# A change to a kernel

A Trainium2 kernel in raw Bass. Each change is traced through the code before it is run; then its result is given, and at the end why.

## The inputs

From the reference program:

~~~python
kernel_name = 'mk_seq_preln_d1_jaxref_r4_d07f15'
_drawn_inputs = setup_inputs
def setup_inputs(seed: int=0):
    np.random.seed(seed)
    _w = jnp.asarray
    def _L0_attn_setup():
        import jax, jax.numpy as jnp
        import numpy as np
        D_MODEL = 256
        NUM_HEADS = 16
        D_HEAD = 64
        N_CTX = 512
        BATCH = 2
        SEQ = 512
        NEG = 10000000000.0
        key = jax.random.key(seed)
        kx, kk, kq, kv, ko = jax.random.split(key, 5)
        s = 1.0 / np.sqrt(D_MODEL)
        x = jax.random.normal(kx, (BATCH, SEQ, D_MODEL), dtype=jnp.float32)
        W_K = jax.random.normal(kk, (NUM_HEADS, D_HEAD, D_MODEL), dtype=jnp.float32) * s
        W_Q = jax.random.normal(kq, (NUM_HEADS, D_HEAD, D_MODEL), dtype=jnp.float32) * s
        W_V = jax.random.normal(kv, (NUM_HEADS, D_HEAD, D_MODEL), dtype=jnp.float32) * s
        W_O = jax.random.normal(ko, (D_MODEL, D_HEAD * NUM_HEADS), dtype=jnp.float32) * s
        return {'x': x, 'W_K': W_K, 'W_Q': W_Q, 'W_V': W_V, 'W_O': W_O}
    _L0_attn_in = _L0_attn_setup()
    def _L0_ffn_setup():
        import jax, jax.numpy as jnp
        import numpy as np
        NUM_EXPERTS = 8
        TOP_K = 2
        D_MODEL = 256
        EXPERT_CAP = 128
        B, S = (4, 512)
        key = jax.random.key(seed)
        ks = jax.random.split(key, 4)
        scale = 1.0 / np.sqrt(D_MODEL)
        x = jax.random.normal(ks[0], (B, S, D_MODEL), dtype=jnp.float32)
        gate_w = jax.random.normal(ks[1], (D_MODEL, NUM_EXPERTS), dtype=jnp.float32) * scale
        w1 = jax.random.normal(ks[2], (NUM_EXPERTS, D_MODEL, EXPERT_CAP), dtype=jnp.float32) * scale
        b1 = jnp.zeros((NUM_EXPERTS, EXPERT_CAP), dtype=jnp.float32)
        w2 = jax.random.normal(ks[3], (NUM_EXPERTS, EXPERT_CAP, D_MODEL), dtype=jnp.float32) * (1.0 / np.sqrt(EXPERT_CAP))
        b2 = jnp.zeros((NUM_EXPERTS, D_MODEL), dtype=jnp.float32)
        return {'x': x, 'gate_w': gate_w, 'w1': w1, 'b1': b1, 'w2': w2, 'b2': b2}
    _L0_ffn_in = _L0_ffn_setup()
    _d = {'L0_attn_x': _L0_attn_in['x'], 'L0_attn_W_K': _L0_attn_in['W_K'], 'L0_attn_W_Q': _L0_attn_in['W_Q'], 'L0_attn_W_V': _L0_attn_in['W_V'], 'L0_attn_W_O': _L0_attn_in['W_O'], 'L0_ffn_gate_w': _L0_ffn_in['gate_w'], 'L0_ffn_w1': _L0_ffn_in['w1'], 'L0_ffn_b1': _L0_ffn_in['b1'], 'L0_ffn_w2': _L0_ffn_in['w2'], 'L0_ffn_b2': _L0_ffn_in['b2']}
    _x0 = _d['L0_attn_x']
    _d['L0_attn_x'] = jax.random.normal(jax.random.fold_in(jax.random.key(seed), 1), (8, 512, 256), dtype=_x0.dtype)
    del _x0
    return _d
def setup_inputs(seed=0):
    import zlib
    import numpy as np
    out = dict(_drawn_inputs(seed))
    spreads = {'L0_ffn_b1': (0.0, 0.1), 'L0_ffn_b2': (0.0, 0.1)}
    factors = {}
    for name, (base, spread) in spreads.items():
        noise = np.random.default_rng([zlib.crc32(name.encode()), seed]).standard_normal(out[name].shape)
        drawn = base * np.exp(spread * noise) if base else spread * noise
        out[name] = jnp.asarray(drawn.astype(out[name].dtype))
    for name, factor in factors.items():
        out[name] = (out[name] * factor).astype(out[name].dtype)
    return out
~~~

## The kernel

This version passes the check below. Parts that the changes do not touch are left out, as marked.

~~~python
from contextlib import ExitStack
import itertools
import concourse.bass as bass
from concourse import mybir
ALU = mybir.AluOpType
ACT = mybir.ActivationFunctionType
AX = mybir.AxisListType
F32 = mybir.dt.float32
F32R = mybir.dt.float32r
I32 = mybir.dt.int32
U32 = mybir.dt.uint32
P = 128
# ... lines 13 to 18 left out
def need(eng, sem, count):
    if count > 0:
        eng.wait_ge(sem, count)
def build_layer(nc, x, wq_t, wk_t, wv_t, wo_t, gate_w, w1, b1_t, w2, b2, out):
    NB, SEQ, D = x.shape
    F = wq_t.shape[1]
    NE, _, CAP = w1.shape
    DH = 64
    NH = F // DH
    NPAIR = NH // 2
    NT = SEQ // P
    NC = D // P
# ... lines 31 to 33 left out
    SW = P * NT * (NT + 1) // 2
    WSZ = NC * F
    NS = NSPARSE
# ... lines 37 to 40 left out
    PT_AT = {0: 0, 1: 512, 3: 896, 2: 1024}
# ... lines 42 to 85 left out
    GB = 2 * P
    REGION = NS * SEQ + GB
# ... lines 88 to 97 stand in the diff
        def bank(name):
            return ctx.enter_context(nc.psum_tensor(name, [P, BANK], F32))
        def sem(name):
            return ctx.enter_context(nc.semaphore(name))
# ... lines 102 to 108 stand in the diff
        s_sb = sb("s_sb", [P, 2, SW])
        pt_sb = sb("pt_sb", [P, 2, 2, SW])
# ... lines 111 to 116 left out
        bn_mv = sb("bn_mv", [P, NT, 2])
# ... lines 118 to 120 left out
        euler = sb("euler", [P, 1])
# ... lines 122 to 129 stand in the diff
        mv_moe = sb("mv_moe", [P, NT, 2])
# ... lines 131 to 134 left out
        before = sb("before", [P, NE, NE])
# ... lines 136 to 141 left out
        tok_w = sb("tok_w", [P, NB, NT])
        counts = sb("counts", [P, 33])
# ... lines 144 to 150 stand in the diff
            return w_part(i, part)[:, a * SEQ:(a + 1) * SEQ]
# ... lines 152 to 158 left out
        w1_both = w_split[:, 4 * WSZ:6 * WSZ].rearrange("p (r n) -> p r n", r=2)
        w2_both = w_split[:, 2 * WSZ:4 * WSZ].rearrange("p (r n) -> p r n", r=2)
# ... lines 161 to 166 stand in the diff
        b2_raw = spare[:, 768:768 + D]
        h_sb = [s_sb[:, r, 0:SEQ] for r in range(2)]
        h_sel = [pt_sb[:, 1, r, 0:SEQ] for r in range(2)]
        xmT = zT[:, :, 0:NC, :]
# ... lines 171 to 182 stand in the diff
                return spare
# ... lines 184 to 193 left out
        up_bank = [kq_bank, pt_bank[0]]
# ... lines 195 to 197 left out
        xgT_bank = sc_bank[0:2]
        hg_bank = [kq_bank[:, 0:GB], sc_bank[2][:, 0:GB]]
# ... lines 200 to 204 left out
        d_small = sem("d_small")
        d_w1, d_w2, d_b2, d_b2lo = sem("d_w1"), sem("d_w2"), sem("d_b2"), sem("d_b2lo")
        d_dup = sem("d_dup")
        d_out = sem("d_out")
# ... lines 209 to 215 left out
        sc_ready, sc_masked = sem("sc_ready"), sem("sc_masked")
        exp_done, inv_done, p_ready = sem("exp_done"), sem("inv_done"), sem("p_ready")
        pt_ready, pt_copied = sem("pt_ready"), sem("pt_copied")
# ... lines 219 to 223 left out
        d_scatter = sem("d_scatter")
        helper_step = sem("helper_step")
        tab_step = sem("tab_step")
        d_pad = sem("d_pad")
        gates_hi, gates_lo, pick_ready = sem("gates_hi"), sem("gates_lo"), sem("pick_ready")
        moe_w_hi, zero_set = sem("moe_w_hi"), sem("zero_set")
        w1_lo, w2_lo, b2_lo = sem("moe_w1_lo"), sem("moe_w2_lo"), sem("moe_b2_lo")
# ... lines 231 to 256 stand in the diff
            if unit[0:2] == ("mxt", NB - 1):
# ... lines 258 to 263 left out
        def x_tiles(b, t, n):
            return x_sb[:, (b * NT + t) * D:(b * NT + t + n) * D]
        block = ctx.enter_context(nc.Block())
        @block.sync
        def _(sp):
# ... lines 269 to 275 left out
            def duplicate(pair):
                sp.wait_ge(kq_lo, 2 * pair + 1)
                need(sp, d_dup, 32 * pair)
                for head, (src, dst) in enumerate(((0, 64), (64, 0))):
                    sp.dma_start(k_dup[dst:dst + 64, pair % 2, head, :, :].bitcast(F32),
                                 k_dup[src:src + 64, pair % 2, head, :, :].bitcast(F32)).then_inc(d_dup, 16)
            duplicate(0)
            sp.wait_ge(w_lo, 2)
            for c in range(2):
# ... lines 285 to 296 stand in the diff
            for a in range(NT):
                sp.dma_start(w1_raw[:, a, :].rearrange("p (e c h) -> p e c h", e=2, c=NC),
                             w1[2 * a:2 * a + 2].rearrange("e (c p) h -> p e c h", p=P)).then_inc(d_w1, 16)
# ... lines 300 to 311 stand in the diff
                sp.dma_start(w2_raw[:, a, :].rearrange("p (e d) -> p e d", e=2),
                             w2[2 * a:2 * a + 2].rearrange("e p d -> p e d")).then_inc(d_w2, 16)
# ... lines 314 to 357 stand in the diff
            pool.memset(minus_half[:, :], -0.5).then_inc(const_set, 1)
# ... lines 359 to 364 left out
            pool.affine_select(out=ident[:, :], in_=ident[:, :], compare_op=ALU.not_equal, fill=1.0,
                               base=0, pattern=[[-1, P]], channel_multiplier=1).then_inc(const_set, 1)
            pool.affine_select(out=mask[:, SEQ - P:SEQ], in_=mask[:, SEQ - P:SEQ], compare_op=ALU.is_ge,
# ... lines 368 to 373 stand in the diff
                pool.wait_ge(pool_step, b + 1)
                pool.tensor_tensor(rstd[:, :], var_eps[:, :], minus_half[:, :], ALU.pow).then_inc(rstd_ready, 1)
            def rsqrt_moe(b):
                pool.wait_ge(ln_moe_step, 2 * b + 2)
                pool.tensor_scalar(var_moe[:, :], mv_moe[:, :, 1], EPS, None, ALU.add).then_inc(moe_pool_step, 1)
# ... lines 379 to 381 left out
            def shift(b):
# ... lines 383 to 397 left out
            def scatter(r, sent):
# ... lines 399 to 405 stand in the diff
                    pool.wait_ge(moe_w_hi, a // 2 + 1)
                    pool.tensor_tensor(w_quarter(2, 1, a), w1_raw[:, a, :],
                                       w_quarter(2, 0, a).bitcast(F32), ALU.subtract).then_inc(w1_lo, 1)
            def w2_low(parts):
                for a in parts:
                    pool.wait_ge(moe_w_hi, a // 2 + 3)
                    pool.tensor_tensor(w_quarter(1, 1, a), w2_raw[:, a, :],
                                       w_quarter(1, 0, a).bitcast(F32), ALU.subtract).then_inc(w2_lo, 1)
# ... lines 414 to 416 left out
            for b in range(NB):
                for h in range(NH):
# ... lines 419 to 422 left out
                    if h == 6 and b == 0:
                        pool.iota(counts[:, 0:32].bitcast(I32), [[1, 32]], base=0, channel_multiplier=0)\
                            .then_inc(const_set, 1)
                        pool.iota(counts[:, 32:33].bitcast(I32), [[0, 1]], base=0, channel_multiplier=1)\
                            .then_inc(const_set, 1)
                    if h in SENT_IN and 0 <= b - 2 < NS:
                        scatter(b - 2, SENT_IN[h])
                    if h == 9 and b > 0:
                        rsqrt_moe(b - 1)
# ... lines 432 to 434 left out
                        w2_low(W2_LO_IN[h])
# ... lines 436 to 482 stand in the diff
                act.wait_ge(landed, count)
                act.activation(dst, src, ACT.Copy).then_inc(done, 1)
            def attention_weight_hi(i, count=16):
                weight_hi(w_raw[i], w_part(i, 0).rearrange("p (c f) -> p c f", c=2), d_w[i], count, w_hi)
            def xnt_hi(unit, bank=aux_bank):
                act.wait_ge(aux_ready, aux_at[unit] + 1)
                act.activation(unit_parts(unit)[:, 0, unit[2], :], bank[:, :], ACT.Copy).then_inc(xn_hi, 1)
            def take_unit(unit, bank=aux_bank):
                kind, b, n = unit
# ... lines 492 to 527 left out
            def z_part(pair):
                act.wait_ge(z_ready, pair + 1)
                need(act, aux_ready, z_used(pair % NPAIR, pair // NPAIR))
                act.activation(zT[:, 0, pair % HALF, :], z_bank[:, :], ACT.Copy).then_inc(z_hi, 1)
            def gate_exp(r):
                act.wait_ge(route_step, routed(r, HEAD))
# ... lines 534 to 540 stand in the diff
# ... lines 541 to 560 left out
            for b in range(NB):
                for h in range(NH):
# ... lines 563 to 591 left out
                    if head == 0:
                        for t in range(NT):
# ... lines 594 to 608 stand in the diff
                act.activation(hg_parts[j % 2][0], hg[j % 2], ACT.Copy).then_inc(hg_hi, 1)
            def use_gelu():
                act.activation(var_eps[:, 0:1], b1_sb[:, 0:1], ACT.Gelu)
            last_head, last_pair = NH * NB - 1, NPAIR * NB - 1
# ... lines 613 to 622 stand in the diff
                act.wait_ge(selT_made, m + 1)
                for t in range(NT):
                    act.activation(selT[m][32 * t:32 * t + 32, t * P:(t + 1) * P],
                                   selT_bank[32 * t:32 * t + 32, 0:P], ACT.Copy).then_inc(selT_ready, 1)
            def normalise_moe(t):
# ... lines 628 to 640 stand in the diff
                    selT_copy(0)
                if j in NORM_IN:
# ... lines 643 to 647 left out
            for m in range(ND):
                for e in range(NE):
# ... lines 650 to 656 stand in the diff
                    act.activation(h_hi[e % 2], h_sel[e % 2], ACT.Copy).then_inc(h_hi_ready, 1)
# ... lines 658 to 660 left out
        def _(dve):
# ... lines 662 to 689 left out
            def normalise(b):
# ... lines 691 to 697 stand in the diff
# ... lines 698 to 700 left out
# ... lines 701 to 707 stand in the diff
                parts, u = unit_parts(unit), unit[2]
                dve.wait_ge(xn_hi, split_at[unit] + 1)
                dve.tensor_tensor(parts[:, 1, u, :], bank[:, :], parts[:, 0, u, :].bitcast(F32),
                                  ALU.subtract).then_inc(aux_free, 1)
# ... lines 712 to 759 left out
                def link(ins):
                    step[0] += 1
                    ins.then_inc(route_step, 1)
                    dve.wait_ge(route_step, step[0])
# ... lines 764 to 795 left out
            def select(r, part=None):
# ... lines 797 to 812 left out
                else:
                    need(dve, selT_made, r - NS)
                    link(dve.tensor_scalar(sel_pad[:, :, 0:2 * NE].rearrange("p t (r e) -> p t r e", r=2),
                                           rank.unsqueeze(2).broadcast_to([P, NT, 2, NE]), 1.5, None, ALU.is_lt))
            def token_weights(r):
                link = linker(r, WEIGHTS)
                chosen = sel[:, :, :].bitcast(F32) if r < NS else sel_pad[:, :, 0:NE]
                link(dve.tensor_tensor(gate[:, :, :], gate[:, :, :], chosen, ALU.mult))
                link(dve.tensor_reduce(tok_w[:, r, :], gate[:, :, :], AX.X, ALU.add))
            def take_places(r):
                n = aux_at["places", r, 0]
                dve.wait_ge(aux_ready, n + 1)
                dve.tensor_tensor(logit[:, :, :], place_part[:, 0:NT, :], base[:, :].unsqueeze(1).broadcast_to(tile_bc),
                                  ALU.add).then_inc(route_step, 1)
                dve.wait_ge(route_step, routed(r, SELECT) + 1)
                dve.tensor_tensor(base[:, :], base[:, :], place_part[:, NT, :], ALU.add).then_inc(aux_free, 1)
            def slots(r):
                link = linker(r, SLOTS, 1)
                at = logit[:, :, :]
                dve.wait_ge(aux_free, aux_at["places", r, 0] + 1)
                link(dve.tensor_tensor(at, at, sel[:, :, :].bitcast(F32), ALU.mult))
# ... lines 834 to 840 stand in the diff
                dve.tensor_scalar(earlier[:, :], mask[:, SEQ - P:SEQ], 0.0, None, ALU.is_lt).then_inc(helper_step, 1)
                dve.tensor_scalar(ones[:, :], mask[:, 0:1], 0.0, None, ALU.is_equal).then_inc(helper_step, 1)
                dve.wait_ge(helper_step, 3)
# ... lines 844 to 850 stand in the diff
                    dve.wait_ge(tab_step, done[0])
                def room(at, *shape):
                    size = 1
                    for n in shape:
                        size *= n
                    space = spare[:, at:at + size]
                    return space if len(shape) == 1 else space.rearrange("p (a b) -> p a b", b=shape[1])
                expert, block_no, channel = counts[:, 0:NE], counts[:, 0:NBLK], counts[:, 32:33]
                most = NS * SEQ // GB
                number, limit, blocks, first, end = (room(32 * i, n) for i, n in
# ... lines 861 to 870 stand in the diff
                    link(dve.tensor_scalar(limit, counts[:, 0:most], float(GB), None, ALU.mult))
                    link(dve.tensor_tensor(over, number.unsqueeze(2).broadcast_to([P, NE, most]),
# ... lines 873 to 888 left out
                if part == 3:
                    link(dve.tensor_scalar(owner, owner, float(NE - 1), None, ALU.min))
                    link(dve.tensor_copy(tab_exp, owner))
                    link(dve.tensor_copy(tab_end, base[:, :]))
                    link(dve.tensor_scalar(hot[:, 0:1], channel, float(NE), None, ALU.subtract))
# ... lines 894 to 911 stand in the diff
# ... lines 912 to 922 left out
            for b in range(NB):
                for h in range(NH):
# ... lines 925 to 967 left out
                    if b == 0 and h == 8:
                        weight_lo(gate_raw[:, :, :], gates_w[:, :, 0, :], gates_w[:, :, 1, :], gates_hi, 1, gates_lo)
                    if b == NB - 1 and h in TABLES_IN:
# ... lines 971 to 992 stand in the diff
# ... lines 993 to 1007 left out
                if j == LOGITS_BESIDE + 2:
# ... lines 1009 to 1015 stand in the diff
                for t in range(NT):
# ... lines 1017 to 1033 stand in the diff
                    last = dve.scalar_tensor_tensor(
                        x_tiles(NS + m, t, 1), y_bank[t // 2][:, (t % 2) * D:(t % 2) * D + D],
                        tok_w[:, NS + m, t:t + 1], x_tiles(NS + m, t, 1), ALU.mult, ALU.add)
                    if t % 2 == 1:
                        last.then_inc(res_ready, 1)
            for m in range(ND):
                for e in range(NE):
# ... lines 1041 to 1060 left out
                        select(NS + 1)
# ... lines 1062 to 1068 stand in the diff
                terms = [(s[i], v[j]) for s, v in pairs for i, j in ((0, 0), (0, 1), (1, 0))]
                for n, (s, v) in enumerate(terms):
                    last = pe.matmul(out_ap, s, v, start=(n == 0), stop=(n == len(terms) - 1))
                return last
# ... lines 1073 to 1181 left out
            for b in range(NB):
                for h in range(NH):
# ... lines 1184 to 1226 left out
                        k_or_q(pair + 1, wq, 1)
# ... lines 1228 to 1248 stand in the diff
                need(pe, yg_ready, j - 1)
                for s in range(2):
                    y = yg_bank[j % 2][:, s * D:(s + 1) * D]
                    pe.matmul(y, block_hot[:, j:j + 1].broadcast_to([P, P]), b2s[0], start=True, stop=False)
                    parts = [hg_parts[j % 2][r][:, s * P:(s + 1) * P] for r in range(2)]
# ... lines 1254 to 1314 left out
            def down(n):
                m, e = n // NE, n % NE
                pe.wait_ge(h_lo_ready, n + 1)
                for t in range(NT):
# ... lines 1319 to 1324 left out
                    for i, j in ((0, 0), (0, 1), (1, 0)):
                        last = pe.matmul(y, h[i], w2s[j][:, e, :], start=False,
# ... lines 1327 to 1332 stand in the diff
# ... lines 1333 to 1368 left out
~~~

## The check

Each version is built for the chip and then run in the instruction-level simulator with its race detector on. The run must end, and the outputs must be finite and agree with the reference within bounds. A version can fail by a data race, a semaphore race, a deadlock, NaN or inf, wrong values, a read of memory that it has not written, or a refusal by the build. The simulator fills memory that was never written with NaN and refuses most reads of bytes that still belong to an earlier tile. The race detector takes semaphore waits and drains, with what follows from them, as order. Queue order serves between TensorE's matmuls and transposes, except in the row-tile case below; on another engine it does not order a compute instruction's write after an earlier compute instruction's read, whatever the distance. It also counts as data races, when nothing orders them, two engines on one PSUM bank and 32-partition quadrant, reads included; two matmuls from different row tiles of one tiling mode into one bank and quadrant; and two Pool instructions in which different Q7 cores both read or both write the same 16 partitions, the cores being counted from each operand's start partition. A wait on an engine's compute instruction covers its earlier compute instructions. Most reads of SBUF or PSUM bytes last written under another tensor's name are refused, padding included.

## Change 1, to the kernel above

~~~diff
--- before.py
+++ after.py
@@ -88,10 +88,12 @@
     NBLK = 2 * NS * SEQ // GB + NE - 1
     SPARE_ROWS = (NE - 1) * GB
     NROWS = NE * REGION + SPARE_ROWS
-    NXG = NYG = 4
-    TAB, TAB_ALL = 21, 30
-    xs = nc.dram_tensor("grouped_x", [NROWS, D], F32, kind="Internal").ap()
-    ys = nc.dram_tensor("grouped_y", [NBLK * GB, D], F32, kind="Internal").ap()
+    NXG, NYG, NROUTE = 4, 10, 14
+    TAB, TAB_ALL = 21, 24
+    xs = nc.dram_tensor("grouped_x", [NROWS, D + 1], F32, kind="Internal").ap()
+    ys = nc.dram_tensor("token_y", [2 * NS * SEQ + GB, D], F32, kind="Internal").ap()
+    def weight_slot(e):
+        return 4 * e - (15 if e >= 4 else 0)
     with ExitStack() as ctx:
         def sb(name, shape, dt=F32):
             return ctx.enter_context(nc.sbuf_tensor(name, shape, dt))
@@ -102,7 +104,7 @@
         x_sb = sb("x_sb", [P, NB * NT * D])
         w_split = sb("w_split", [P, 4 * 2 * WSZ], F32R)
         xnT = sb("xnT", [P, 2, 2, NC, SEQ], F32R)
-        xn = sb("xn", [P, NT, D])
+        xn = sb("xn", [P, NT, D + 1])
         k_dup = sb("k_dup", [P, 2, 2, 2, SEQ], F32R)
         q_stk = sb("q_stk", [P, 2, 2, SEQ], F32R)
         v_sb = sb("v_sb", [P, NT, F])
@@ -122,8 +124,9 @@
         neg_max = sb("neg_max", [P, 2, NT])
         row_sum = sb("row_sum", [P, 2, NT])
         row_inv = sb("row_inv", [P, 2, NT])
-        b1_sb = sb("b1_sb", [P, NE])
-        b1_now = sb("b1_now", [P, 2])
+        b1_sb = sb("b1_sb", [P, weight_slot(NE - 1) + 1])
+        pad_route = sb("pad_route", [P, 2], I32)
+        route = sb("route", [P, NROUTE, 2], U32)
         gate_raw = sb("gate_raw", [P, NC, NE])
         gates_w = sb("gates_w", [P, NC, 2, NE], F32R)
         pick = sb("pick", [P, NE], F32R)
@@ -144,7 +147,7 @@
         base = sb("base", [P, NE])
         place = sb("place", [P, 2, NT])
         tab_int = sb("tab_int", [P, 2 * NBLK + NE], I32)
-        index = sb("index", [P, NS, NT, 2], U32)
+        index = sb("index", [P, NT, 2], U32)
         def w_part(i, part):
             return w_split[:, (2 * i + part) * WSZ:(2 * i + part + 1) * WSZ]
         def w_quarter(i, part, a):
@@ -161,6 +164,7 @@
         b2s = [w_part(0, 0)[:, r * D:(r + 1) * D] for r in range(2)]
         selT = [w_part(0, 0)[:, 2 * D + r * SEQ:2 * D + (r + 1) * SEQ] for r in range(2)]
         block_hot = earlier[:, 0:NBLK]
+        tab_slot = counts[:, 0:NBLK].bitcast(I32)
         tab_row, tab_exp, tab_end = (tab_int[:, i * NBLK:(i + 1) * NBLK if i < 2 else 2 * NBLK + NE] for i in range(3))
         w1_raw = w2_raw = v_sb[:, :, 0:SEQ]
         spare = xn[:, :, :].rearrange("p t d -> p (t d)")
@@ -171,12 +175,14 @@
         h_hi = [k_dup[:, 0, r, 0, :] for r in range(2)]
         h_lo = [k_dup[:, 0, r, 1, :] for r in range(2)]
         xg = [xnT[:, 1, i // 2, i % 2, :].bitcast(F32) for i in range(NXG)]
-        xgT = [[k_dup[:, 1, i, r, :] for r in range(2)] for i in range(2)]
+        xgT = [s_sb[:, i, SEQ:2 * SEQ] for i in range(2)]
         hg_parts = [[q_stk[:, 1, i, r * GB:(r + 1) * GB] for r in range(2)] for i in range(2)]
-        w1_now = [q_stk[:, 0, i, :] for i in range(2)]
+        w1_now = [s_sb[:, i, 2 * SEQ:2 * SEQ + NC * CAP] for i in range(2)]
         done_pt = pt_sb[:, 0, :, :].rearrange("p a n -> p (a n)")
         hg = [done_pt[:, i * GB:(i + 1) * GB] for i in range(2)]
-        yg = [done_pt[:, 2 * GB + i * 2 * D:2 * GB + (i + 1) * 2 * D] for i in range(NYG)]
+        yg = ([done_pt[:, 2 * GB + i * 2 * D:2 * GB + (i + 1) * 2 * D] for i in range(4)]
+              + [v_sb[:, t, SEQ:2 * SEQ] for t in range(NT)] + [pt_sb[:, 1, r, SEQ:2 * SEQ] for r in range(2)])
+        v_flat = v_sb[:, :, :].rearrange("p t f -> p (t f)")
         got = [v_sb[:, 2 * i:2 * i + 2, :].rearrange("p a n -> p (a n)") for i in range(2)]
         def rank_space(r):
             if r >= NS:
@@ -231,26 +237,27 @@
         d_xg = [sem(f"d_xg{i}") for i in range(NXG)]
         d_yg = [sem(f"d_yg{i}") for i in range(NYG)]
         w1_copied = sem("w1_copied")
-        xgT_ready, xgT_hi, xgT_lo = sem("xgT_ready"), sem("xgT_hi"), sem("xgT_lo")
+        xgT_ready, xgT_copied = sem("xgT_ready"), sem("xgT_copied")
+        d_w1_raw = sem("d_w1_raw")
+        pad_set, route_set = sem("pad_route_set"), sem("route_set")
         hg_up, hg_ready, hg_hi, hg_lo = sem("hg_up"), sem("hg_ready"), sem("hg_hi"), sem("hg_lo")
         yg_down, yg_ready = sem("yg_down"), sem("yg_ready")
         d_got = [sem(f"d_got{i}") for i in range(2)]
-        d_last = [sem(f"d_last{t}") for t in range(NT)]
         got_sum, got_used = sem("got_sum"), sem("got_used")
         up_ready, h_ready, mask_ready = sem("up_ready"), sem("h_ready"), sem("mask_ready")
         h_sel_ready, h_hi_ready, h_lo_ready = sem("h_sel_ready"), sem("h_hi_ready"), sem("h_lo_ready")
         y_ready, res_ready = sem("y_ready"), sem("res_ready")
         selT_made, selT_ready = sem("selT_made"), sem("selT_ready")
         GATES_BESIDE, COMPARE_BESIDE, SELECT_BESIDE, WEIGHTS_BESIDE = 1, 2, (3, 4), 8
-        STATS_BESIDE, RSQRT_IN, NORM_IN, MXT_IN, LOGITS_BESIDE = (5, 6, 7), 8, (11, 12, 13, 14), (17, 19), 22
+        STATS_BESIDE, RSQRT_IN, NORM_IN, MXT_IN, LOGITS_BESIDE = (5, 6, 7), 5, (13, 14, 15, 16), (19, 21), 24
         SELT_IN = 6
         GATES_AT, SELECT_AT, SELT_AT = 0, 1, 3
-        COMBINE_AT = {(0, 4): 0, (0, 7): 1, (1, 2): 2, (1, 5): 3, (1, 7): 4}
-        TABLES_IN = (6, 7, 8, 9, 10, 11)
+        COMBINE_AT = {(0, 5): 0, (0, 7): 1, (1, 1): 2, (1, 3): 3, (1, 5): 4, (1, 6): 5}
+        TABLES_IN = (6, 7, 8, 9, 10)
         W1_HI_IN, W2_HI_IN = {10: 0, 11: 1}, {13: 0, 14: 1}
         W1_LO_IN, W2_LO_IN = {11: (0, 1), 12: (2, 3)}, {13: (0, 1), 14: (2, 3)}
-        SENT = list(itertools.product(range(NT), range(2)))
-        SENT_IN = {3: SENT[0:3], 4: SENT[3:6], 5: SENT[6:8]}
+        SENT = [(t, k) for k in range(2) for t in range(NT)]
+        SENT_IN = {3: SENT[0:4], 4: SENT[4:6], 5: SENT[6:8]}
         def divides_on_pool(b, h):
             return not (b == 0 and h < 2)
         def unit_parts(unit):
@@ -285,12 +292,20 @@
                 sp.dma_start(w_raw[3][:, c, :].rearrange("p (g d) -> p g d", g=NG // 2),
                              wo_t[c * (F // 2):(c + 1) * (F // 2), :].rearrange("(g p) d -> p g d", p=P))\
                   .then_inc(d_w[3], 16)
-            sp.dma_start(b1_sb[:, :], b1_t).then_inc(d_small, 16)
+            for e in (0, 4):
+                first = weight_slot(e)
+                sp.dma_start(b1_sb[:, first:first + 13:4].unsqueeze(2), b1_t[:, e:e + 4].unsqueeze(2))\
+                  .then_inc(d_small, 16)
             sp.dma_start(gate_raw[:, :, :], gate_w.rearrange("(c p) e -> p c e", p=P)).then_inc(d_small, 16)
             duplicate(1)
             for b in range(2, NB):
                 sp.dma_start(x_tiles(b, 0, NT).rearrange("p (t d) -> p t d", t=NT),
                              x[b].rearrange("(t p) d -> p t d", p=P)).then_inc(d_x, 16)
+            sp.wait_ge(pad_set, 1)
+            no_token = pad_route[:, :].bitcast(F32).unsqueeze(2)
+            for i in range(NE - 1):
+                at = NE * REGION + i * GB
+                sp.dma_start(xs[at:at + GB, D:D + 1].rearrange("(s p) d -> p s d", p=P), no_token).then_inc(d_pad, 16)
             for pair in range(2, NPAIR * NB - 2):
                 duplicate(pair)
             sp.wait_ge(z_ready, NPAIR * (NB - 1) + HALF)
@@ -300,12 +315,14 @@
             duplicate(NPAIR * NB - 2)
             zeros = mask[:, 0:D]
             sp.wait_ge(tab_step, TAB)
-            sp.dma_start(xs[NE * REGION:NROWS, :].rearrange("(s p) d -> p s d", p=P),
+            sp.dma_start(xs[NE * REGION:NROWS, 0:D].rearrange("(s p) d -> p s d", p=P),
                          zeros.unsqueeze(1).broadcast_to([P, SPARE_ROWS // P, D])).then_inc(d_pad, 16)
             for e in range(NE):
                 end = sp.value_load(tab_end[0:1, e:e + 1], min_val=e * REGION, max_val=e * REGION + NS * SEQ)
-                sp.dma_start(xs[bass.ds(end, GB), :].rearrange("(s p) d -> p s d", p=P),
+                sp.dma_start(xs[bass.ds(end, GB), 0:D].rearrange("(s p) d -> p s d", p=P),
                              zeros.unsqueeze(1).broadcast_to([P, 2, D])).then_inc(d_pad, 16)
+                sp.dma_start(xs[bass.ds(end, GB), D:D + 1].rearrange("(s p) d -> p s d", p=P), no_token)\
+                  .then_inc(d_pad, 16)
             duplicate(NPAIR * NB - 1)
             for a in range(NT):
                 sp.wait_ge(w1_lo, a + 1)
@@ -314,44 +331,59 @@
             def load_block(j):
                 row = sp.value_load(tab_row[0:1, j:j + 1], min_val=0, max_val=NROWS - GB)
                 need(sp, xgT_ready, j - NXG + 1)
-                sp.dma_start(xg[j % NXG], xs[bass.ds(row, GB), :].rearrange("(p s) d -> p (s d)", s=2))\
-                  .then_inc(d_xg[j % NXG], 16)
-            def store_block(j):
-                sp.wait_ge(yg_ready, j + 1)
-                sp.dma_start(ys[j * GB:(j + 1) * GB, :].rearrange("(p s) d -> p (s d)", s=2), yg[j % NYG])\
-                  .then_inc(d_yg[j % NYG], 16)
+                sp.dma_start(xg[j % NXG].rearrange("p (s d) -> p s d", s=2),
+                             xs[bass.ds(row, GB), 0:D].rearrange("(p s) d -> p s d", s=2)).then_inc(d_xg[j % NXG], 16)
+                if j >= NROUTE:
+                    old = j - NROUTE
+                    sp.wait_ge(d_yg[old % NYG], 32 * (old // NYG + 1))
+                sp.dma_start(route[:, j % NROUTE, :].bitcast(F32).unsqueeze(2),
+                             xs[bass.ds(row, GB), D:D + 1].rearrange("(p s) d -> p s d", s=2)).then_inc(d_xg[j % NXG], 16)
+            def load_w1_again(parts):
+                for a in parts:
+                    sp.wait_ge(w2_lo, a + 1)
+                    sp.dma_start(w1_raw[:, a, :].rearrange("p (e c h) -> p e c h", e=2, c=NC),
+                                 w1[a:a + 5:4].rearrange("e (c p) h -> p e c h", p=P)).then_inc(d_w1_raw, 16)
             sp.wait_ge(d_scatter, 16 * 2 * NT * NS)
-            sp.wait_ge(d_pad, 16 * (NE + 1))
+            sp.wait_ge(d_pad, 16 * (3 * NE))
             sp.wait_ge(kq_ready, 2 * NPAIR * NB)
             for j in range(NXG):
                 load_block(j)
+            load_w1_again((0, 1))
             sp.wait_ge(zero_set, 1)
             for t in range(NT):
                 sp.dma_start(b2_raw[32 * t:32 * t + NE, :], b2).then_inc(d_b2, 16)
+            load_w1_again((2, 3))
             sp.wait_ge(b2_lo, 1)
             for t in range(NT):
                 sp.dma_start(b2s[0][32 * t + NE:32 * t + 2 * NE, :].bitcast(F32),
                              b2s[1][32 * t:32 * t + NE, :].bitcast(F32)).then_inc(d_b2lo, 16)
-            load_block(NXG)
-            for j in range(NBLK):
-                if j + NXG + 1 < NBLK:
-                    load_block(j + NXG + 1)
-                store_block(j)
+            for j in range(NXG, NBLK):
+                load_block(j)
             def store_result(b):
                 sp.dma_start(out[b].rearrange("(t p) d -> p t d", p=P),
                              x_tiles(b, 0, NT).rearrange("p (t d) -> p t d", t=NT)).then_inc(d_out, 16)
-            for b in range(NS - 1):
-                if b == 3:
+            def load_results(r):
+                need(sp, got_used, r - 1)
+                for k in range(2):
+                    at = (k * NS + r) * SEQ
+                    sp.dma_start(got[r % 2][:, k * NT * D:(k + 1) * NT * D].rearrange("p (t d) -> p t d", t=NT),
+                                 ys[at:at + SEQ, :].rearrange("(t p) d -> p t d", p=P)).then_inc(d_got[r % 2], 16)
+            for i in range(NYG):
+                sp.wait_ge(d_yg[i], 32 * len(range(i, NBLK, NYG)))
+            load_results(0)
+            load_results(1)
+            for r in range(NS):
+                sp.wait_ge(got_used, r + 1)
+                if r + 2 < NS:
+                    load_results(r + 2)
+                store_result(r)
+                if r == 2:
                     sp.wait_ge(res_ready, 2)
                     store_result(NS)
-                sp.wait_ge(got_used, b + 1)
-                store_result(b)
-            sp.wait_ge(res_ready, 4)
-            store_result(NS + 1)
             for u in range(2):
-                sp.wait_ge(got_used, NS + u)
-                sp.dma_start(out[NS - 1][u * 2 * P:(u + 1) * 2 * P, :].rearrange("(t p) d -> p t d", p=P),
-                             x_tiles(NS - 1, 2 * u, 2).rearrange("p (t d) -> p t d", t=2)).then_inc(d_out, 16)
+                sp.wait_ge(res_ready, 3 + u)
+                sp.dma_start(out[NB - 1][u * 2 * P:(u + 1) * 2 * P, :].rearrange("(t p) d -> p t d", p=P),
+                             x_tiles(NB - 1, 2 * u, 2).rearrange("p (t d) -> p t d", t=2)).then_inc(d_out, 16)
             sp.wait_ge(d_out, 16 * (NB + 1))
         @block.gpsimd
         def _(pool):
@@ -368,6 +400,7 @@
                                fill=-NEG, base=0, pattern=[[-1, P]], channel_multiplier=1).then_inc(const_set, 1)
             pool.affine_select(out=before[:, :, :], in_=before[:, :, :], compare_op=ALU.is_ge, fill=0.0,
                                base=-1, pattern=[[1, NE], [-1, NE]], channel_multiplier=0).then_inc(const_set, 1)
+            pool.iota(pad_route[:, :], [[P, 2]], base=2 * NS * SEQ, channel_multiplier=1).then_inc(pad_set, 1)
             def rsqrt(b):
                 pool.wait_ge(ln_step, 2 * b + 2)
                 pool.tensor_scalar(var_eps[:, :], bn_mv[:, :, 1], EPS, None, ALU.add).then_inc(pool_step, 1)
@@ -399,7 +432,12 @@
                 if sent[0] == SENT[0]:
                     pool.wait_ge(route_step, routed(r, SLOTS))
                 for t, k in sent:
-                    pool.indirect_dma_start(xs, bass.IndirectOffsetOnAxis(ap=index[:, r, t, k:k + 1], axis=0),
+                    if t == 0:
+                        need(pool, d_scatter, 16 * NT * (2 * r + k))
+                        pool.iota(xn[:, :, D:D + 1].bitcast(I32), [[P, NT], [0, 1]], base=(k * NS + r) * SEQ,
+                                  channel_multiplier=1).then_inc(route_set, 1)
+                        pool.wait_ge(route_set, 2 * r + k + 1)
+                    pool.indirect_dma_start(xs, bass.IndirectOffsetOnAxis(ap=index[:, t, k:k + 1], axis=0),
                                             xn[:, t, :], None).then_inc(d_scatter, 16)
             def w1_low(parts):
                 for a in parts:
@@ -436,47 +474,19 @@
                     if h == 14 and b == NB - 1:
                         pool.wait_ge(aux_ready, aux_at["mxt", NB - 2, 1] + 1)
                         pool.memset(b2_raw, 0.0).then_inc(zero_set, 1)
-            def block_weights(j):
-                e = pool.value_load(tab_exp[0:1, j:j + 1], min_val=0, max_val=NE - 1)
-                if j == 0:
-                    pool.wait_ge(sc_ready, 3 * (NH * NB - 2))
-                    pool.wait_ge(w1_lo, 4)
-                need(pool, hg_up, j - 1)
-                need(pool, hg_ready, j - 1)
-                pool.tensor_copy(b1_now[:, j % 2:j % 2 + 1], b1_sb[:, bass.ds(e, 1)])
-                pool.tensor_copy(w1_now[j % 2].rearrange("p (r n) -> p r n", r=2),
-                                 w1_both[:, :, bass.ds(e * (NC * CAP), NC * CAP)]).then_inc(w1_copied, 1)
-            def hidden_lo(j):
-                pool.wait_ge(hg_hi, j + 1)
-                pool.tensor_tensor(hg_parts[j % 2][1], hg[j % 2], hg_parts[j % 2][0].bitcast(F32), ALU.subtract)\
-                    .then_inc(hg_lo, 1)
+            def block_scatter(j):
+                pool.wait_ge(yg_ready, j + 1)
+                pool.wait_ge(d_xg[j % NXG], 32 * (j // NXG + 1))
+                for i in range(2):
+                    pool.indirect_dma_start(ys, bass.IndirectOffsetOnAxis(ap=route[:, j % NROUTE, i:i + 1], axis=0),
+                                            yg[j % NYG][:, i * D:(i + 1) * D], None).then_inc(d_yg[j % NYG], 16)
             pool.wait_ge(moe_w_hi, 5)
             pool.tensor_tensor(b2s[1], b2_raw, b2s[0].bitcast(F32), ALU.subtract).then_inc(b2_lo, 1)
-            pool.wait_ge(tab_step, TAB)
-            block_weights(0)
-            block_weights(1)
-            hidden_lo(0)
             for j in range(NBLK):
-                if j + 2 < NBLK:
-                    block_weights(j + 2)
-                if j + 1 < NBLK:
-                    hidden_lo(j + 1)
+                block_scatter(j)
                 if j == RSQRT_IN:
                     rsqrt_moe(NB - 1)
                     shift(NB - 1)
-            def gather(r):
-                need(pool, got_used, r - 1)
-                for t in range(NT):
-                    for k in range(2):
-                        at = (k * NT + t) * D
-                        pool.indirect_dma_start(got[r % 2][:, at:at + D], None, ys,
-                                                bass.IndirectOffsetOnAxis(ap=index[:, r, t, k:k + 1], axis=0))\
-                            .then_inc(d_last[t] if r == NS - 1 else d_got[r % 2], 16)
-            pool.wait_ge(tab_step, TAB_ALL)
-            for i in range(NYG):
-                pool.wait_ge(d_yg[i], 16 * len(range(i, NBLK, NYG)))
-            for r in range(NS):
-                gather(r)
         @block.scalar
         def _(act):
             def weight_hi(src, dst, landed, count, done):
@@ -534,7 +544,7 @@
                 act.activation(gate[:, :, :], logit[:, :, :], ACT.Exp).then_inc(route_exp, 1)
             def prepare_experts(b, h):
                 if b == 0 and h == 7:
-                    weight_hi(gate_raw[:, :, :], gates_w[:, :, 0, :], d_small, 32, gates_hi)
+                    weight_hi(gate_raw[:, :, :], gates_w[:, :, 0, :], d_small, 48, gates_hi)
                     for t in range(NT):
                         r = slice(32 * t, 32 * t + 32)
                         last = act.activation(pick[r, :], ident[r, 32 * t:32 * t + NE], ACT.Copy)
@@ -594,15 +604,19 @@
                             take_unit(("v0", 0, t), start_bank[t % 2])
                         attention_weight_hi(3, 32)
                     prepare_experts(b, h)
-            def xg_hi(j):
-                act.wait_ge(xgT_ready, j + 1)
+            slots = []
+            def block_weights(j):
+                slots.append(act.value_load(tab_slot[0:1, j:j + 1], min_val=0, max_val=weight_slot(NE - 1)))
+                if j < 2:
+                    act.wait_ge(pt_ready, 3 * (NH * NB - 1 + j))
+                    act.wait_ge(d_w1_raw, 16 * NT)
                 need(act, hg_up, j - 1)
-                act.activation(xgT[j % 2][0], xgT_bank[j % 2][:, :], ACT.Copy).then_inc(xgT_hi, 1)
+                act.activation(w1_now[j % 2], v_flat[:, bass.ds(slots[j] * (NC * CAP), NC * CAP)], ACT.Copy)\
+                   .then_inc(w1_copied, 1)
             def hidden(j):
                 act.wait_ge(hg_up, j + 1)
-                act.wait_ge(w1_copied, j + 1)
                 need(act, hg_lo, j - 1)
-                act.activation(hg[j % 2], hg_bank[j % 2], ACT.Gelu, bias=b1_now[:, j % 2:j % 2 + 1])\
+                act.activation(hg[j % 2], hg_bank[j % 2], ACT.Gelu, bias=b1_sb[:, bass.ds(slots[j], 1)])\
                    .then_inc(hg_ready, 1)
                 act.wait_ge(hg_ready, j + 1)
                 need(act, yg_down, j - 1)
@@ -613,10 +627,11 @@
             z_part(last_pair - 1)
             pt_copy(last_head, 0)
             pt_copy(last_head, 1)
-            xg_hi(0)
+            act.wait_ge(tab_step, TAB_ALL)
+            block_weights(0)
             pt_copy(last_head, 2)
-            xg_hi(1)
             use_gelu()
+            block_weights(1)
             z_part(last_pair)
             hidden(0)
             def selT_copy(m):
@@ -628,13 +643,13 @@
                 act.wait_ge(shift_ready, 1)
                 act.wait_ge(b2_lo, 1)
                 act.wait_ge(route_step, routed(NS, SELECT))
-                last = act.activation(xn[:, t, :], x_tiles(NB - 1, t, 1), ACT.Identity,
+                last = act.activation(xn[:, t, 0:D], x_tiles(NB - 1, t, 1), ACT.Identity,
                                       bias=shift_moe[:, t:t + 1], scale=rstd_moe[:, t:t + 1])
                 if t == NT - 1:
                     last.then_inc(xm_ready, 1)
             for j in range(NBLK):
                 if j + 2 < NBLK:
-                    xg_hi(j + 2)
+                    block_weights(j + 2)
                 if j + 1 < NBLK:
                     hidden(j + 1)
                 if j == SELT_IN + 1:
@@ -650,7 +665,7 @@
                     n = m * NE + e
                     act.wait_ge(up_ready, n + 1)
                     need(act, h_sel_ready, n - 1)
-                    act.activation(h_sb[e % 2], up_bank[e % 2][:, :], ACT.Gelu, bias=b1_sb[:, e:e + 1])\
+                    act.activation(h_sb[e % 2], up_bank[e % 2][:, :], ACT.Gelu, bias=b1_sb[:, weight_slot(e):weight_slot(e) + 1])\
                        .then_inc(h_ready, 1)
                     act.wait_ge(h_sel_ready, n + 1)
                     need(act, y_ready, n - 1)
@@ -691,7 +706,7 @@
                 dve.wait_ge(rstd_ready, b + 1)
                 need(dve, d_scatter, 16 * 2 * NT * min(max(b - 2, 0), NS))
                 for t in range(NT):
-                    last = dve.tensor_scalar(xn[:, t, :], x_tiles(b, t, 1), bn_mv[:, t, 0:1],
+                    last = dve.tensor_scalar(xn[:, t, 0:D], x_tiles(b, t, 1), bn_mv[:, t, 0:1],
                                              rstd[:, t:t + 1], ALU.subtract, ALU.mult)
                 last.then_inc(xn_ready, 1)
             def normalise_moe(b):
@@ -701,7 +716,7 @@
                 else:
                     dve.wait_ge(d_scatter, 16 * 2 * NT * NS)
                 for t in range(NT):
-                    last = dve.tensor_scalar(xn[:, t, :], x_tiles(b, t, 1), mv_moe[:, t, 0:1],
+                    last = dve.tensor_scalar(xn[:, t, 0:D], x_tiles(b, t, 1), mv_moe[:, t, 0:1],
                                              rstd_moe[:, t:t + 1], ALU.subtract, ALU.mult)
                 last.then_inc(xm_ready, 1)
             def xnt_lo(unit, bank=aux_bank):
@@ -834,7 +849,8 @@
                 link(dve.tensor_reduce(place[:, 0, :], at, AX.X, ALU.max))
                 link(dve.tensor_reduce(place[:, 1, :], at, AX.X, ALU.add))
                 link(dve.tensor_tensor(place[:, 1, :], place[:, 1, :], place[:, 0, :], ALU.subtract))
-                link(dve.tensor_copy(index[:, r, :, :].rearrange("p t k -> p k t"), place[:, :, :]))
+                need(dve, d_scatter, 16 * 2 * NT * r)
+                link(dve.tensor_copy(index[:, :, :].rearrange("p t k -> p k t"), place[:, :, :]))
             def constants():
                 dve.wait_ge(const_set, 11)
                 dve.tensor_copy(counts[:, :], counts[:, :].bitcast(I32)).then_inc(helper_step, 1)
@@ -844,7 +860,7 @@
                 dve.tensor_scalar(base[:, :], counts[:, 0:NE], float(REGION), None, ALU.mult).then_inc(helper_step, 1)
                 dve.wait_ge(helper_step, 4)
             def block_tables(part):
-                done = [(0, 5, 10, 15, TAB, 26)[part]]
+                done = [(0, 5, 10, 15, TAB)[part]]
                 def link(ins):
                     done[0] += 1
                     ins.then_inc(tab_step, 1)
@@ -861,10 +877,6 @@
                                                      enumerate((NE, most, NE, NE, NE)))
                 owner, passed, hot = room(160, NBLK), room(224, NBLK), room(288, 2)
                 over, ahead, past = room(320, NE, most), room(448, NE, NE), room(512, NBLK, NE)
-                start, shift, jump = room(32, NE), room(96, NE), room(0, NE - 1)
-                row, move = room(320, NS * NT * 2), room(384, NS * NT * 2)
-                beyond = room(512, NS * NT * 2, NE - 1)
-                where = index[:, :, :, :].rearrange("p b t k -> p (b t k)")
                 if part == 0:
                     dve.wait_ge(d_scatter, 16 * 2 * NT * NS)
                     link(dve.scalar_tensor_tensor(number, expert, -float(REGION), base[:, :], ALU.mult, ALU.add))
@@ -894,18 +906,9 @@
                     link(dve.tensor_scalar(past[:, :, 0], owner, channel, None, ALU.is_equal))
                     link(dve.scalar_tensor_tensor(block_hot, owner, hot[:, 0:1], past[:, :, 0], ALU.is_equal, ALU.add))
                 if part == 4:
-                    link(dve.tensor_scalar(start, expert, float(REGION), None, ALU.mult))
-                    link(dve.scalar_tensor_tensor(shift, first, float(GB), start, ALU.mult, ALU.subtract))
-                    link(dve.tensor_tensor(jump, shift[:, 1:NE], shift[:, 0:NE - 1], ALU.subtract))
-                    link(dve.tensor_copy(row, where))
-                    link(dve.tensor_tensor(beyond, row.unsqueeze(2).broadcast_to([P, NS * NT * 2, NE - 1]),
-                                           start[:, 1:NE].unsqueeze(1).broadcast_to([P, NS * NT * 2, NE - 1]), ALU.is_ge))
-                if part == 5:
-                    link(dve.tensor_tensor(beyond, beyond, jump.unsqueeze(1).broadcast_to([P, NS * NT * 2, NE - 1]),
-                                           ALU.mult))
-                    link(dve.tensor_reduce(move, beyond, AX.X, ALU.add))
-                    link(dve.tensor_tensor(row, row, move, ALU.add))
-                    link(dve.tensor_copy(where, row))
+                    link(dve.tensor_scalar(past[:, :, 1], owner, 3.5, -15.0, ALU.is_gt, ALU.mult))
+                    link(dve.scalar_tensor_tensor(passed, owner, 4.0, past[:, :, 1], ALU.mult, ALU.add))
+                    link(dve.tensor_copy(tab_slot, passed))
             dve.wait_ge(d_x0, 16)
             stats(0)
             normalise(0)
@@ -971,22 +974,31 @@
                         block_tables(TABLES_IN.index(h))
                     if b == NB - 1 and h == 11:
                         normalise_moe(b - 1)
-            def xg_lo(j):
-                dve.wait_ge(xgT_hi, j + 1)
-                dve.tensor_tensor(xgT[j % 2][1], xgT_bank[j % 2][:, :], xgT[j % 2][0].bitcast(F32), ALU.subtract)\
-                   .then_inc(xgT_lo, 1)
+            def xg_copy(j):
+                if j < 2:
+                    dve.wait_ge(pt_ready, 3 * (NH * NB - 1 + j))
+                dve.wait_ge(xgT_ready, j + 1)
+                need(dve, hg_up, j - 1)
+                dve.tensor_copy(xgT[j % 2], xgT_bank[j % 2][:, :]).then_inc(xgT_copied, 1)
+            def hidden_lo(j):
+                dve.wait_ge(hg_hi, j + 1)
+                dve.tensor_tensor(hg_parts[j % 2][1], hg[j % 2], hg_parts[j % 2][0].bitcast(F32), ALU.subtract)\
+                   .then_inc(hg_lo, 1)
             def block_output(j):
                 dve.wait_ge(yg_down, j + 1)
-                need(dve, d_yg[j % NYG], 16 * (j // NYG))
+                need(dve, d_yg[j % NYG], 32 * (j // NYG))
                 dve.tensor_copy(yg[j % NYG], yg_bank[j % 2][:, :]).then_inc(yg_ready, 1)
             last_pair = NPAIR * NB - 1
             z_part(last_pair - 1)
-            xg_lo(0)
-            xg_lo(1)
+            xg_copy(0)
+            xg_copy(1)
             z_part(last_pair)
+            hidden_lo(0)
             for j in range(NBLK):
                 if j + 2 < NBLK:
-                    xg_lo(j + 2)
+                    xg_copy(j + 2)
+                if j + 1 < NBLK:
+                    hidden_lo(j + 1)
                 if j == 0:
                     for u in range(2):
                         add_output(("o1", NB - 1, u), end_bank[u])
@@ -1009,7 +1021,7 @@
                     route_head(NB - 1)
             def combine(r):
                 parts = got[r % 2]
-                dve.wait_ge(d_got[r % 2], 16 * 2 * NT * (r // 2 + 1))
+                dve.wait_ge(d_got[r % 2], 32 * (r // 2 + 1))
                 dve.tensor_tensor(parts[:, 0:NT * D], parts[:, 0:NT * D], parts[:, NT * D:2 * NT * D], ALU.add)\
                    .then_inc(got_sum, 1)
                 dve.wait_ge(got_sum, r + 1)
@@ -1017,17 +1029,6 @@
                     last = dve.scalar_tensor_tensor(x_tiles(r, t, 1), parts[:, t * D:(t + 1) * D], tok_w[:, r, t:t + 1],
                                                     x_tiles(r, t, 1), ALU.mult, ALU.add)
                 last.then_inc(got_used, 1)
-            def combine_last(r):
-                parts = got[r % 2]
-                for t in range(NT):
-                    first, second = (parts[:, (k * NT + t) * D:(k * NT + t + 1) * D] for k in range(2))
-                    dve.wait_ge(d_last[t], 16 * 2)
-                    dve.tensor_tensor(first, first, second, ALU.add).then_inc(got_sum, 1)
-                    dve.wait_ge(got_sum, r + 1 + t)
-                    last = dve.scalar_tensor_tensor(x_tiles(r, t, 1), first, tok_w[:, r, t:t + 1], x_tiles(r, t, 1),
-                                                    ALU.mult, ALU.add)
-                    if t % 2 == 1:
-                        last.then_inc(got_used, 1)
             def result(m, tiles):
                 dve.wait_ge(y_ready, NE * (m + 1))
                 for t in tiles:
@@ -1062,7 +1063,6 @@
                     if (m, e) in COMBINE_AT:
                         combine(COMBINE_AT[m, e])
             result(ND - 1, range(NT))
-            combine_last(NS - 1)
         @block.tensor
         def _(pe):
             def split_product(out_ap, pairs):
@@ -1228,21 +1228,21 @@
                     if h % 2 == 1 and pair + 2 < NPAIR * NB:
                         k_or_q(pair + 2, wk, 0)
             def block_transposes(j):
-                pe.wait_ge(d_xg[j % NXG], 16 * (j // NXG + 1))
-                need(pe, xgT_lo, j - 1)
+                pe.wait_ge(d_xg[j % NXG], 32 * (j // NXG + 1))
+                need(pe, xgT_copied, j - 1)
                 for c in range(NC):
                     for s in range(2):
                         last = pe.transpose(xgT_bank[j % 2][:, c * GB + s * P:c * GB + (s + 1) * P],
                                             xg[j % NXG][:, s * D + c * P:s * D + (c + 1) * P], ident[:, :])
                 last.then_inc(xgT_ready, 1)
             def block_up(j):
-                pe.wait_ge(xgT_lo, j + 1)
+                pe.wait_ge(xgT_copied, j + 1)
                 pe.wait_ge(w1_copied, j + 1)
                 need(pe, hg_ready, j - 1)
-                split_product(hg_bank[j % 2],
-                              [([w1_now[j % 2][:, (r * NC + c) * CAP:(r * NC + c + 1) * CAP] for r in range(2)],
-                                [xgT[j % 2][r][:, c * GB:(c + 1) * GB] for r in range(2)]) for c in range(NC)])\
-                    .then_inc(hg_up, 1)
+                for c in range(NC):
+                    last = pe.matmul(hg_bank[j % 2], w1_now[j % 2][:, c * CAP:(c + 1) * CAP],
+                                     xgT[j % 2][:, c * GB:(c + 1) * GB], start=(c == 0), stop=(c == NC - 1))
+                last.then_inc(hg_up, 1)
             def block_down(j):
                 expert = pe.value_load(tab_exp[0:1, j:j + 1], min_val=0, max_val=NE - 1)
                 pe.wait_ge(hg_lo, j + 1)
@@ -1327,6 +1327,7 @@
                                          stop=(e == NE - 1 and t % 2 == 1 and i == 1))
                 last.then_inc(y_ready, 1)
             pe.wait_ge(hg_ready, NBLK)
+            pe.wait_ge(w1_lo, 4)
             pe.wait_ge(pick_ready, 1)
             pe.wait_ge(z_lo, NPAIR * NB)
             pe.wait_ge(aux_free, aux_at["o1", NB - 1, 1] + 1)
~~~

### Trace

1. Hunks in order.
- `xs` rows grow to `D + 1`. `ys` becomes `token_y`, with `2*NS*SEQ + GB` rows. `NYG` becomes 10, `NROUTE` is 14 and `TAB_ALL` is 24.
- `xn` and `b1_sb` widen, `pad_route` and `route` are new, and `index` loses its batch axis.
- `tab_slot` lies in `counts`; `xgT` and `w1_now` lie in `s_sb`; `yg` gains slots in `v_sb` and `pt_sb`.
- Semaphores, table parts and schedule places change.
- SP: split b1 load, pad routes, route loads, second w1 load, plain result loads, new stores.
- Pool: `iota` of token rows, `block_scatter`; weight copies, `hidden_lo` and gathers removed.
- ACT: `block_weights` and a dynamic bias. DVE: `xg_copy`, `hidden_lo`, shorter tables. PE: one plain product per chunk, and a `w1_lo` wait.

2. Sizes. `COMBINE_AT` now names six batches, and two dense batches remain of NB = 8, so NS = 6. NBLK = 2\*6\*512/256 + 7 = 31. `counts` has 33 columns; `tab_slot` takes 0..30 and leaves the channel column 32. `SW` = 1280, so `xgT` at 512..1023 and `w1_now` at 1024..1279 fit beside `h_sb` at 0..511. The first four `yg` slots end at 512 + 2048 = 2560, exactly the size of `done_pt`.

3. Weight slots. `weight_slot` gives 0, 4, 8, 12, then 1, 5, 9, 13. `w1[a:a+5:4]` puts experts a and a+4 at slots 4a and 4a+1 of `v_flat`. The two b1 loads write the same columns, and no printed read touches another. Table part 4 computes 4\*owner − 15 above 3.5 in three links, 21 to 24. ACT waits `tab_step, TAB_ALL` before its first load. Slot 13 ends at element 3584 of 4096.

4. Is `w1_raw` overwritten too early? SP waits `w2_lo, a + 1`, and Pool's subtraction itself waited for the high copy, so both readers are done. `block_weights` waits `d_w1_raw, 16 * NT`, all four loads. The `yg` slots in `v_sb` use columns 512 up, while weight slots are 0 or 1 modulo 4, below 512. The concrete bytes are disjoint.

5. Reuse of `s_sb`. ACT and DVE wait `pt_ready` at 381 for j=0 and 384 for j=1, one full head apart at three increments a head. `need(..., hg_up, j - 1)` protects later trips: j=2 wants 1, j=30 wants 29. PE's `xgT_copied, j - 1` protects the PSUM bank. Both operands are F32 `s_sb`, so dropping the split does not reduce the weights to one rounded part.

6. Can moved `hidden_lo` deadlock or race? DVE trip 0 does `xg_copy(2)`, needing `hg_up` 1, then `hidden_lo(1)`, then output 0. Block 0's up product needs `w1_copied` 1 and `xgT_copied` 1, both issued before the loops. The write of `hg_parts[...][1]` follows `hg_hi`, which ACT raised after `yg_down, j - 1`, so PE has finished with block j−2. PE's loop order is left out; nothing printed forms a cycle.

7. Token column. `SENT` is now k-major. The `iota` for (r,k) waits `16 * NT * (2*r + k)`: 0, 64, 128 and finally 704, each exactly the scatters issued before it. `route_set` covers its own write. `index` is rewritten only after `128 * r`. Normalisation writes only 0:D. These accesses are ordered.

8. Padding counts. Seven early columns, one spare-row write and sixteen region writes give 24, and SP waits `16 * (3 * NE)`. Every row a block reads has data and a route.

9. Route slots. Each block raises `d_xg` by 32; block 4 is issued only after `xgT_ready` 1, so a first-load wait cannot be filled by the second. For j=14 SP waits `d_yg[0]` at 32; for j=30, old=16, it waits `d_yg[6]` at 64. Block 10 cannot scatter before DVE has seen block 0's 32. These waits hold.

10. Results. Token rows are `(k*NS+r)*SEQ + t*128 + p`, read back by the same formula. SP waits every `d_yg[i]` in full first. `got` loads use `got_used`; `d_out` gets 6+1+2 = 9 increments. `result(0)` is in omitted lines and is not judged.

11. Do two block scatters write the same `ys` row? Every padding region receives the same `pad_route`: offsets 0..255 map to 6144..6399. Within one scatter the padding destinations differ. Across blocks they repeat. Spare blocks all read these routes, and the partial last block of each expert starts again at 6144. For example, two experts' partial blocks with at least two padding rows left both write rows 6144 and 6145.

12. Is there order between them? `block_scatter(j)` waits `yg_ready, j + 1` and `d_xg`, neither a completion of scatter j−1. DVE's `need(dve, d_yg[j % NYG], 32 * (j // NYG))` orders only block j−10. SP's `d_yg` wait concerns block j−14. The Trainium skill's DMA page says DMAs on one engine or queue are not ordered in their writes; only the full completion semaphore orders them. Pool's common queue therefore does not close this.

13. Does it matter? No real token reads rows 6144 up, so the values are harmless. The earlier scatters into `xs` go to disjoint rows, and the old `ys` stores were disjoint too, so neither shows overlapping indirect writes being accepted. Whether the detector resolves indirect rows is not visible here. If it does, nearby padded blocks are an unordered DRAM write pair.

14. Remaining operands. ACT's bias at `bass.ds(slots[j], 1)` is a per-partition [P,1] SBUF operand, legal in kind. The Pool `iota` touches SBUF only. The widened `spare` keeps `b2_raw` inside 1028 elements, and table room ends at 760.

15. Weighing. Counts, slots and lifetimes otherwise close. The one access pair left open is the repeated padding rows of `token_y`, met in the block phase on any schedule. The forecast is a data race there, with real doubt because the conflict is numerically benign and depends on tracking indirect rows.

Verdict before the run: it fails with a data race (chance of passing: 48 in 100).

### Result

The version was refused by the build.

~~~text
ValueError: Your last dimension for b1_sb ap.ap=[[14, 128], [4, 4]] isn't contiguous! This results in O(n) DMAs for 1 element each. Fix or silence with `dma_start(..., allow_slow_non_contiguous=True)` or `with nc.allow_non_contiguous_dma(reason=...)`, which add [1, 1] padding
  line 1367, in kernel: build_layer(nc, out=y, **args)
  line 274, in build_layer: @block.sync
  line 297, in _: sp.dma_start(b1_sb[:, first:first + 13:4].unsqueeze(2), b1_t[:, e:e + 4].unsqueeze(2))\
~~~

## Why change 1 failed

Another version passed the same check. Against the failing version (the hunks that bear on the fault; 5 others are left out):

~~~diff
--- before.py
+++ after.py
@@ -91,7 +91,7 @@
     NXG, NYG, NROUTE = 4, 10, 14
     TAB, TAB_ALL = 21, 24
     xs = nc.dram_tensor("grouped_x", [NROWS, D + 1], F32, kind="Internal").ap()
-    ys = nc.dram_tensor("token_y", [2 * NS * SEQ + GB, D], F32, kind="Internal").ap()
+    ys = nc.dram_tensor("token_y", [2 * NS * SEQ + (2 * NE - 1) * GB, D], F32, kind="Internal").ap()
     def weight_slot(e):
         return 4 * e - (15 if e >= 4 else 0)
     with ExitStack() as ctx:
@@ -164,6 +163,8 @@
         b2s = [w_part(0, 0)[:, r * D:(r + 1) * D] for r in range(2)]
         selT = [w_part(0, 0)[:, 2 * D + r * SEQ:2 * D + (r + 1) * SEQ] for r in range(2)]
         block_hot = earlier[:, 0:NBLK]
+        free_route = tok_w[:, :, :].rearrange("p b t -> p (b t)")[:, 0:2 * (NE - 1)]
+        pad_route = gate_raw[:, :, :].rearrange("p c e -> p (c e)")
         tab_slot = counts[:, 0:NBLK].bitcast(I32)
         tab_row, tab_exp, tab_end = (tab_int[:, i * NBLK:(i + 1) * NBLK if i < 2 else 2 * NBLK + NE] for i in range(3))
         w1_raw = w2_raw = v_sb[:, :, 0:SEQ]
@@ -294,7 +295,8 @@
                   .then_inc(d_w[3], 16)
             for e in (0, 4):
                 first = weight_slot(e)
-                sp.dma_start(b1_sb[:, first:first + 13:4].unsqueeze(2), b1_t[:, e:e + 4].unsqueeze(2))\
+                sp.dma_start(b1_sb[:, first:first + 13:4].unsqueeze(2), b1_t[:, e:e + 4].unsqueeze(2),
+                             allow_slow_non_contiguous=True)\
                   .then_inc(d_small, 16)
             sp.dma_start(gate_raw[:, :, :], gate_w.rearrange("(c p) e -> p c e", p=P)).then_inc(d_small, 16)
             duplicate(1)
@@ -302,10 +304,10 @@
                 sp.dma_start(x_tiles(b, 0, NT).rearrange("p (t d) -> p t d", t=NT),
                              x[b].rearrange("(t p) d -> p t d", p=P)).then_inc(d_x, 16)
             sp.wait_ge(pad_set, 1)
-            no_token = pad_route[:, :].bitcast(F32).unsqueeze(2)
             for i in range(NE - 1):
                 at = NE * REGION + i * GB
-                sp.dma_start(xs[at:at + GB, D:D + 1].rearrange("(s p) d -> p s d", p=P), no_token).then_inc(d_pad, 16)
+                sp.dma_start(xs[at:at + GB, D:D + 1].rearrange("(s p) d -> p s d", p=P),
+                             free_route[:, 2 * i:2 * i + 2].unsqueeze(2), allow_slow_non_contiguous=True).then_inc(d_pad, 16)
             for pair in range(2, NPAIR * NB - 2):
                 duplicate(pair)
             sp.wait_ge(z_ready, NPAIR * (NB - 1) + HALF)
@@ -315,13 +317,15 @@
             duplicate(NPAIR * NB - 2)
             zeros = mask[:, 0:D]
             sp.wait_ge(tab_step, TAB)
+            sp.wait_ge(pad_set, 2)
             sp.dma_start(xs[NE * REGION:NROWS, 0:D].rearrange("(s p) d -> p s d", p=P),
                          zeros.unsqueeze(1).broadcast_to([P, SPARE_ROWS // P, D])).then_inc(d_pad, 16)
             for e in range(NE):
                 end = sp.value_load(tab_end[0:1, e:e + 1], min_val=e * REGION, max_val=e * REGION + NS * SEQ)
                 sp.dma_start(xs[bass.ds(end, GB), 0:D].rearrange("(s p) d -> p s d", p=P),
                              zeros.unsqueeze(1).broadcast_to([P, 2, D])).then_inc(d_pad, 16)
-                sp.dma_start(xs[bass.ds(end, GB), D:D + 1].rearrange("(s p) d -> p s d", p=P), no_token)\
+                sp.dma_start(xs[bass.ds(end, GB), D:D + 1].rearrange("(s p) d -> p s d", p=P),
+                             pad_route[:, 2 * e:2 * e + 2].unsqueeze(2), allow_slow_non_contiguous=True)\
                   .then_inc(d_pad, 16)
             duplicate(NPAIR * NB - 1)
             for a in range(NT):
@@ -337,12 +341,14 @@
                     old = j - NROUTE
                     sp.wait_ge(d_yg[old % NYG], 32 * (old // NYG + 1))
                 sp.dma_start(route[:, j % NROUTE, :].bitcast(F32).unsqueeze(2),
-                             xs[bass.ds(row, GB), D:D + 1].rearrange("(p s) d -> p s d", s=2)).then_inc(d_xg[j % NXG], 16)
+                             xs[bass.ds(row, GB), D:D + 1].rearrange("(p s) d -> p s d", s=2),
+                             allow_slow_non_contiguous=True).then_inc(d_xg[j % NXG], 16)
             def load_w1_again(parts):
                 for a in parts:
                     sp.wait_ge(w2_lo, a + 1)
-                    sp.dma_start(w1_raw[:, a, :].rearrange("p (e c h) -> p e c h", e=2, c=NC),
-                                 w1[a:a + 5:4].rearrange("e (c p) h -> p e c h", p=P)).then_inc(d_w1_raw, 16)
+                    for i in range(2):
+                        sp.dma_start(w1_raw[:, a, i * NC * CAP:(i + 1) * NC * CAP].rearrange("p (c h) -> p c h", c=NC),
+                                     w1[a + 4 * i].rearrange("(c p) h -> p c h", p=P)).then_inc(d_w1_raw, 16)
             sp.wait_ge(d_scatter, 16 * 2 * NT * NS)
             sp.wait_ge(d_pad, 16 * (3 * NE))
             sp.wait_ge(kq_ready, 2 * NPAIR * NB)
~~~

The build stops at the first b1 load, `sp.dma_start(b1_sb[:, first:first + 13:4].unsqueeze(2), b1_t[:, e:e + 4].unsqueeze(2))`. `weight_slot(NE - 1) + 1` is 28 - 15 + 1 = 14, so a row of `b1_sb` holds 14 elements. For `e` = 0 the slice `0:13:4` takes columns 0, 4, 8 and 12. That is the printed `[[14, 128], [4, 4]]`: 128 partitions, then four elements at step 4. The `unsqueeze(2)` does not appear in the checked pattern, so its last dimension has step 4 and counts as non-contiguous. The rule comes from the message: in a raw Bass kernel like this one, a `dma_start` whose last dimension is stepped like this, and so not contiguous, is refused unless `allow_slow_non_contiguous=True` or the context manager is given. The DMA skill page says such a last dimension lowers to one descriptor per element, which is a cost.

The repair adds `allow_slow_non_contiguous=True` to this call. It silences the check: the same elements still go to the same columns one by one. The routing-column DMAs on `xs[..., D:D + 1]`, with rows of `D + 1` elements, have the same shape of access and get the same flag. They would likely have been refused next (not run).

On a chip. The build refuses this version, so no program exists and nothing reaches a chip.

The trace in hindsight. Step 3 is where it went wrong. It read "The two b1 loads write the same columns" and checked only which columns are filled, never the step of the slice `first:first + 13:4` as a DMA operand. Step 14 then tested the ACT bias operand and the Pool `iota`, and no DMA pattern. Steps 7 to 9 counted the traffic of the routing column without asking about its stride. The replaced line `sp.dma_start(b1_sb[:, :], b1_t)` was contiguous, and the new one steps by 4 and carries no flag. Step 15 says that counts, slots and lifetimes otherwise close, which the refusal does not contradict, but it left this operand out of the weighing, and its forecast of a data race named the wrong failure.

The repeated padding rows of steps 11 and 12 are real in the code: every region received the same `pad_route`, and no wait orders neighbouring scatters. Whether the detector would report them is not run. The passing version does not have them: the padding rows at the end of `ys` grow from `GB` to `(2 * NE - 1) * GB`, and `pad_route` with `free_route` gives each expert and each spare block its own.

To carry over. When a change adds a column-sliced or stepped DMA operand, write out its [step, count] list without size-1 dimensions and check that the last step is 1, or that the call carries the explicit permission, before studying races.
